# A change to a kernel

A Trainium2 kernel in raw Bass. Each change is traced through the code before it is run; then its result is given, and at the end why.

## The kernel

This version passes the check below. Parts that the changes do not touch are left out, as marked.

~~~python
from contextlib import ExitStack
import numpy as np
import concourse.bass as bass
from concourse import mybir
P = 128
F32 = mybir.dt.float32
F32R = mybir.dt.float32r
BF16 = mybir.dt.bfloat16
U8 = mybir.dt.uint8
ALU = mybir.AluOpType
ACT = mybir.ActivationFunctionType
AX_X = mybir.AxisListType.X
RMAX = bass.bass_isa.ReduceOp.max
EPS = 1e-5
QMAX = 127.0
ROUND = 12582912.0
NEG = -float(2.0 ** 100)
LORA_SCALE = 2.0
def decoder_layer(nc, x, ctxT, mask, wqT, wkT, wvT, woT, wQ, wK, wV, wO, wfcT, bfc, Afc, BfcT,
                  wpjT, bpj, Apj, BpjT, cos, sin, out):
    NB, T, D = x.shape
    QT = T // P
    KD = D // P
    H = 16
    DH = D // H
    HH = H // 2
    HI = DH // 2
    S2 = mask.shape[2]
    XD = wQ.shape[1]
    XM = XD // P
    DX = XD // H
    R = Afc.shape[0]
    F = wfcT.shape[1]
    FM = F // P
    PAIR = 2 * S2
    W = 256
    STK = 3 * DH
    SX = STK + 2
    SCALE = float(DH) ** -0.5
    XSCALE = float(DX) ** -0.5
    with ExitStack() as ctx:
        def sb(name, shape, dt=F32):
            return ctx.enter_context(nc.sbuf_tensor(name, shape, dt))
        def sem(name):
            return ctx.enter_context(nc.semaphore(name))
        bank = ctx.enter_context(nc.psum_tensor("banks", [P, 8, 512], F32))
# ... lines 47 to 52 left out
        sin_t = sb("sin_t", [P, T])
        bfc_t = sb("bfc_t", [P, FM])
# ... lines 55 to 66 stand in the diff
        st_a = sb("st_a", [P, QT, 6])
# ... lines 68 to 71 left out
        rot = sb("rot", [P, 2, 2, T])
# ... lines 73 to 80 left out
        probs = sb("probs", [P, 8, 3 * P])
# ... lines 82 to 87 left out
        x2 = sb("x2", [P, QT, D])
        st_b = sb("st_b", [P, QT, 6])
# ... lines 90 to 99 stand in the diff
        mask_bf = sb("mask_bf", [P, QT, 2, S2], BF16)
# ... lines 101 to 104 left out
        LOAD = KD * XD
        work = sb("work", [P, max(2 * LOAD, 4 * T + 16 * S2 + 3 * QT * D)])
# ... lines 107 to 112 left out
        x2b, xn_b, y = (work[:, o + j * QT * D:o + (j + 1) * QT * D].rearrange("p (q d) -> p q d", q=QT)
                        for j in range(3))
# ... lines 115 to 131 stand in the diff
        rot_dram = nc.dram_tensor("rot_dram", [2, 2, 2, P, T], F32, kind="Internal").ap()
# ... lines 133 to 144 stand in the diff
        xaT_ps, xaT_hi, xaT_lo = sem("xaT_ps"), sem("xaT_hi"), sem("xaT_lo")
        qk_ps, v_ps, v_ok = sem("qk_ps"), sem("v_ps"), sem("v_ok")
        trig, rot_ok, rot_hi, rot_lo = sem("trig"), sem("rot_ok"), sem("rot_hi"), sem("rot_lo")
        rot_st, stack_ld, shift_ld = sem("rot_st"), sem("stack_ld"), sem("shift_ld")
        s_ps, s_max = sem("s_ps"), sem("s_max")
        m_split, mT_ps, mT_ok = sem("m_split"), sem("mT_ps"), sem("mT_ok")
        st_ps, p_ok, pv_ps, causal_ok = sem("st_ps"), sem("p_ok"), sem("pv_ps"), sem("causal_ok")
        u_ok, ut_ps, rca_ok, att_ok = sem("u_ok"), sem("ut_ps"), sem("rca_ok"), sem("att_ok")
        atT_ps, att_hi, att_lo = sem("atT_ps"), sem("att_hi"), sem("att_lo")
        lna_ve, lnb_ve = sem("lna_ve"), sem("lnb_ve")
        o_ps, x1_ok = sem("o_ps"), sem("x1_ok")
        lnb_st, lnb_mv, lnb_rs, xn_b_ok = sem("lnb_st"), sem("lnb_mv"), sem("lnb_rs"), sem("xn_b_ok")
# ... lines 157 to 168 left out
        def elements(first, step):
            def run(eng):
# ... lines 171 to 176 left out
                step(NB - 1, NB - 2, None, None)
# ... lines 178 to 199 stand in the diff
            return w.rearrange("(k p) n -> p k n", p=P)
        @block.sync
        def _(sp):
# ... lines 203 to 213 stand in the diff
                sp.dma_start(x_in[:], x[n].rearrange("(q p) d -> p q d", p=P)).then_inc(x_ld, 16)
            def store_rotated(n):
                sp.wait_ge(stack_ld, 16 * STACK_DMAS * n)
                sp.sem_inc(waited_sp, 1)
                for w in range(2):
                    for piece, done in ((0, rot_hi), (1, rot_lo)):
                        sp.wait_ge(done, 2 * n + w + 1)
                        sp.sem_inc(waited_sp, 1)
                        sp.dma_start(rot_dram[w, piece].rearrange("j x t -> x j t"),
                                     rot_s[piece][:, w].bitcast(F32)).then_inc(rot_st, 16)
            def stacks(n, half):
# ... lines 225 to 227 left out
                if not (isinstance(n, int) and n == 0):
                    sp.wait_ge(st_ps, HH * (n - 1) + HH // 2 * (half + 1))
                    sp.sem_inc(waited_sp, 1)
                part = slice(half * HH // 2, (half + 1) * HH // 2)
                for w, (stack, pieces, one) in enumerate(((q_stack, 0, 2 * DH), (k_stack, DH, 0))):
                    rows = rot_dram[w].rearrange("c j (i g p) t -> p (c j i) g t", g=HH, p=2)
                    for p in range(2):
                        at = 64 * p + pieces
                        sp.dma_start(stack[at:at + 2 * DH, part, :].bitcast(F32),
                                     rows[p, :, part]).then_inc(stack_ld, 16)
                        at = 64 * p + one
                        sp.dma_start(stack[at:at + DH, part, :].bitcast(F32),
# ... lines 240 to 246 stand in the diff
                sp.dma_start(mask_u8[:], mask[b].rearrange("(q p) s -> p q s", p=P)).then_inc(mask_ld, 16)
                sp.wait_ge(s2_ps, 4 * b)
                sp.sem_inc(waited_sp, 1)
                for piece in range(2):
                    for p in range(2):
                        dst = k2[piece][64 * p:64 * p + DX, 0:XM * PAIR].bitcast(F32)
                        sp.dma_start(
                            dst.rearrange("p (m a s) -> p m a s", a=2, s=S2)[:, :, p, :],
                            k2_dram[piece, 64 * p:64 * p + DX].rearrange("p m (b s) -> p m b s", s=S2)[:, :, b, :]
# ... lines 256 to 272 stand in the diff
                    store_rotated(n)
# ... lines 274 to 291 left out
        def _(pool):
# ... lines 293 to 304 left out
            pool.memset(v_aug[:, :, :, DH:DH + 1], 1.0).then_inc(const_ok, 1)
# ... lines 306 to 345 stand in the diff
                    pool.wait_ge(ut_ps, a - 1)
                pool.tensor_tensor(rot[:, w, 0, :], tcos[:, 0, :], tsin[:, 1, :], ALU.subtract)
                pool.tensor_tensor(rot[:, w, 1, :], tcos[:, 1, :], tsin[:, 0, :], ALU.add).then_inc(rot_ok, 1)
                pool.wait_ge(rot_hi, 2 * a + w + 1)
                pool.wait_ge(rot_ok, 2 * a + w + 1)
                if w == 0 and not (isinstance(a, int) and a == 0):
                    pool.wait_ge(rot_st, 16 * 4 * a)
                pool.tensor_tensor(rot_s[1][:, w], rot[:, w], rot_s[0][:, w].bitcast(F32),
                                   ALU.subtract).then_inc(rot_lo, 1)
# ... lines 355 to 371 left out
            def residual_bias(b):
                pool.wait_ge(x2_ok, b + 1)
                pool.wait_ge(y_ok, b)
                for q in range(QT):
                    last = pool.tensor_tensor(x2b[:, q, :], x2[:, q, :], bpj_t[:], ALU.add)
# ... lines 377 to 390 stand in the diff
                    rotate(n, 0)
# ... lines 392 to 402 left out
                if A:
                    causal(a, 2)
# ... lines 405 to 417 stand in the diff
                    pool.wait_ge(y_ok, b + 1)
# ... lines 419 to 422 left out
        def _(pe):
# ... lines 424 to 427 left out
            def both(pr, *index):
# ... lines 429 to 435 stand in the diff
                        pe.wait_ge(kx_lo, n - 3)
                    for k in range(KD):
                        mm = product(bank[:, 3 + n % 4, 0:HS], both(wk2, slice(None), k, slice(m * P, m * P + P)),
                                     both(ctx_s, slice(None), k, slice(half * HS, (half + 1) * HS)),
                                     k == 0, k == KD - 1)
# ... lines 441 to 447 stand in the diff
                    n = 2 * t + half
                    if n >= 4:
                        pe.wait_ge(vx_ok, n - 3)
                    for k in range(KD):
                        mm = product(bank[0:rows, 3 + n % 4, :], both(ctx_s, slice(None), k, slice(t * P, t * P + rows)),
                                     both(wq2, slice(None), k, slice(half * 512, (half + 1) * 512)),
                                     k == 0, k == KD - 1)
# ... lines 455 to 473 stand in the diff
                    pe.wait_ge(trig, 2)
# ... lines 475 to 498 left out
            def scores(a, g, rotated):
# ... lines 500 to 513 left out
                for q in (1, 0):
                    for p in range(2):
                        rows = slice(64 * p, 64 * p + STK)
# ... lines 517 to 526 left out
            def shifted(a, g):
# ... lines 528 to 532 left out
                for k in (1, 0):
                    for p in range(2):
                        rows = slice(64 * p, 64 * p + SX)
# ... lines 536 to 538 left out
            def weigh(a, g):
# ... lines 540 to 544 left out
                dst = halves(2)[:, g % 2, :]
# ... lines 546 to 564 left out
                mm.then_inc(atT_ps, 1)
# ... lines 566 to 571 stand in the diff
                                     both(wo, slice(None), k), k == 0, k == KD - 1)
# ... lines 573 to 580 left out
            def queries(b, g):
                if g == 0:
# ... lines 583 to 588 stand in the diff
                        mm = product(halves(3 + g)[:, c, :], both(wq2, slice(None), k, slice(m * P, (m + 1) * P)),
                                     both(xbT, slice(None), k), k == 0, k == KD - 1)
                mm.then_inc(q2_ps, 1)
            def scores2(b, g):
# ... lines 593 to 598 left out
                for c in range(2):
                    m = 2 * g + c
                    dst = halves(3 + c)
# ... lines 602 to 630 left out
                mm.then_inc(c2_ps, 1)
# ... lines 632 to 637 stand in the diff
# ... lines 638 to 643 left out
            def hidden(b, g):
                if g == 0:
# ... lines 646 to 651 stand in the diff
                        mm = product(halves(3 + g)[:, c, :], both(wfc, slice(None), k, slice(m * P, (m + 1) * P)),
                                     both(xbT, slice(None), k), k == 0, k == KD - 1)
# ... lines 654 to 659 stand in the diff
# ... lines 660 to 664 left out
# ... lines 665 to 675 stand in the diff
                A, B, N, M = (e is not None for e in (a, b, n, m))
                if A:
                    rotated = n + 1 if N else a + 1
                if B:
# ... lines 680 to 686 left out
# ... lines 687 to 708 stand in the diff
# ... lines 709 to 741 left out
                if B:
# ... lines 743 to 748 stand in the diff
# ... lines 749 to 754 left out
                if A:
# ... lines 756 to 763 stand in the diff
# ... lines 764 to 783 left out
# ... lines 784 to 821 stand in the diff
# ... lines 822 to 829 left out
            def rotated(a, w):
                act.wait_ge(rot_ok, 2 * a + w + 1)
                if w == 0 and not (isinstance(a, int) and a == 0):
                    act.wait_ge(rot_st, 16 * 4 * a)
                copy(rot_s[0][:, w], rot[:, w], rot_hi)
# ... lines 835 to 838 left out
            def exponentials(a, g, rotated):
                act.wait_ge(st_ps, HH * a + g + 1)
                if g < 4:
                    if g == 0:
# ... lines 843 to 850 stand in the diff
                n = 2 * g % 8
                act.activation(probs[:, n:n + 2, :], bank[:, bk:bk + 2, P:4 * P], ACT.Exp,
                               scale=SCALE).then_inc(p_ok, 1)
            def unnormalised(a, c, rotated):
# ... lines 855 to 862 stand in the diff
                copy(attn_s[0].rearrange("p k t -> p (k t)"), bank[:, 0, :], att_hi)
# ... lines 864 to 900 left out
# ... lines 901 to 914 stand in the diff
                if A:
                    turned = n + 1 if N else a + 1
                if B:
# ... lines 918 to 934 left out
# ... lines 935 to 966 stand in the diff
# ... lines 967 to 987 left out
# ... lines 988 to 1024 stand in the diff
# ... lines 1025 to 1034 left out
                dve.tensor_scalar(rs[:], mv[:, :, 1:2], EPS, None, ALU.add).then_inc(ve_ok, 1)
            def norm(src, xn, mv, rs, sems, n):
# ... lines 1037 to 1056 left out
            def rotary(a, w):
                dve.wait_ge(qk_ps, 2 * a + w + 1)
                if w == 0:
                    if isinstance(a, int) and a == 0:
# ... lines 1061 to 1066 stand in the diff
                    dve.wait_ge(rot_ok, 2 * a + w)
                for dst, table in ((tcos, cos_t), (tsin, sin_t)):
                    last = dve.tensor_tensor(dst, halves(2 - w),
                                             table[:].rearrange("p t -> p () t").broadcast_to([P, 2, T]), ALU.mult)
                last.then_inc(trig, 1)
            def maxima(a, h):
# ... lines 1073 to 1076 left out
                dve.tensor_reduce(mneg[:, :, h % 2, h // 2], bank[:, h % 3, 0:3 * P].rearrange("p (c n) -> p c n", n=P),
                                  AX_X, ALU.max, negate=True).then_inc(s_max, 1)
# ... lines 1079 to 1099 left out
            def residual_a(a):
# ... lines 1101 to 1103 left out
                dve.tensor_tensor(x1[:], halves(0), x_res[:], ALU.add).then_inc(x1_ok, 1)
# ... lines 1105 to 1111 left out
            def statistics_b(b, n):
                dve.wait_ge(x1_ok if n == 0 else x2_ok, b + 1)
# ... lines 1114 to 1119 stand in the diff
                low(xbT[1][:].rearrange("p k t -> p (k t)"), bank[:, 7 * n, :],
# ... lines 1121 to 1124 left out
            def softmax2(b, g):
# ... lines 1126 to 1129 left out
                dve.tensor_reduce(mx2[:, r], ps, AX_X, ALU.max).then_inc(mx2_ok, 1)
# ... lines 1131 to 1146 left out
            def residual_b(b):
                dve.wait_ge(o2_ps, 4 * b + 4)
                dve.wait_ge(x2b_ok, b)
                dve.tensor_tensor(x2[:], halves(7), x1[:], ALU.add).then_inc(x2_ok, 1)
# ... lines 1151 to 1153 left out
            def result(b):
# ... lines 1155 to 1157 left out
                dve.tensor_tensor(y, halves(7), x2b, ALU.add).then_inc(y_ok, 1)
            def first():
                statistics_a(0)
# ... lines 1161 to 1173 stand in the diff
                A, B, N, M = (e is not None for e in (a, b, n, m))
                if B:
# ... lines 1176 to 1180 left out
                    mask_bias(b)
# ... lines 1182 to 1198 stand in the diff
                    softmax2(b, 1)
# ... lines 1200 to 1204 left out
                if A:
# ... lines 1206 to 1212 stand in the diff
# ... lines 1213 to 1245 left out
                if B:
                    residual_b(b)
                    statistics_b(b, 1)
# ... lines 1249 to 1264 stand in the diff
                if B:
# ... lines 1266 to 1270 left out
                if A:
# ... lines 1272 to 1279 stand in the diff
                    norm_b(a, 0)
# ... lines 1281 to 1289 left out
def rotary_tables(tokens, head_width, repeat):
    half = head_width // 2
    theta = np.float32(10000.0) ** (np.float32(-2.0) * np.arange(half, dtype=np.float32) / np.float32(head_width))
    angles = np.arange(tokens, dtype=np.float32)[None, :] * theta.astype(np.float32)[:, None]
    rows = [np.repeat(f(angles).astype(np.float32), repeat, axis=0) for f in (np.cos, np.sin)]
    return rows
def kernel(x, ctx_1024, mask_BxSxS2_bk1, L0_attn_W_q, L0_attn_W_k, L0_attn_W_v, L0_attn_W_o, L0_xattn_W_Q,
# ... lines 1297 to 1321 left out
    for name in IN_ORDER:
        a = np.ascontiguousarray(laid[name])
        arrays[f"in_{name}"] = a
        args.append(nc.dram_tensor(f"in_{name}", a.shape, mybir.dt.from_np(a.dtype), kind="ExternalInput").ap())
# ... lines 1326 to 1329 left out
~~~

## The check

Each version is built for the chip and then run in the instruction-level simulator with its race detector on. The run must end, and the outputs must be finite and agree with the reference within bounds. A version can fail by a data race, a semaphore race, a deadlock, NaN or inf, wrong values, a read of memory that it has not written, or a refusal by the build. The simulator fills memory that was never written with NaN and refuses most reads of bytes that still belong to an earlier tile.

## Change 1, to the kernel above

~~~diff
--- before.py
+++ after.py
@@ -55,12 +55,15 @@
         bpj_t = sb("bpj_t", [P, D])
         def pair(name, shape):
             return sb(name + "_hi", shape, F32R), sb(name + "_lo", shape, F32R)
-        wqkv = pair("wqkv", [P, KD, 3 * D])
-        wo = pair("wo", [P, KD, D])
-        wq2 = pair("wq2", [P, KD, XD])
-        wo2 = pair("wo2", [P, XM, D])
-        wfc = pair("wfc", [P, KD, F])
-        wpj = pair("wpj", [P, FM, D])
+        KW = (XM - 1) * PAIR + W
+        low_shapes = {"wqkv": [P, KD, 3 * D], "wo": [P, KD, D], "wq2": [P, KD, XD], "wo2": [P, XM, D],
+                      "wfc": [P, KD, F], "wpj": [P, FM, D], "q2": [P, XM, T], "k2": [P, KW]}
+        with ExitStack() as before:
+            raws = {name: before.enter_context(nc.sbuf_tensor(name + "_raw", [P, int(np.prod(shape[1:]))], F32))
+                    for name, shape in low_shapes.items()}
+        lows = {name: sb(name + "_lo", shape, F32R) for name, shape in low_shapes.items()}
+        wqkv, wo, wq2, wo2, wfc, wpj, q2, k2 = ((sb(name + "_hi", shape, F32R), lows[name])
+                                                for name, shape in low_shapes.items())
         x_in = sb("x_in", [P, QT, D])
         x_res = sb("x_res", [P, QT, D])
         xn_a = sb("xn_a", [P, QT, D])
@@ -90,10 +93,7 @@
         mv_b = sb("mv_b", [P, QT, 2])
         rs_b = sb("rs_b", [P, QT, 1])
         xbT = pair("xbT", [P, KD, T])
-        q2 = pair("q2", [P, XM, T])
         hid = q2
-        KW = (XM - 1) * PAIR + W
-        k2 = pair("k2", [P, KW])
         v2w = sb("v2", [P, XD])
         v2 = v2w[0:S2]
         mask_u8 = sb("mask_u8", [P, QT, S2], U8)
@@ -115,17 +115,21 @@
         NS = NB * S2
         HS = NS // 2
         VT = -(-NS // P)
-        raw = [work[:, 0:LOAD], work[:, LOAD:2 * LOAD]]
         wk2 = [v[:].rearrange("p m t -> p (m t)").rearrange("p (k n) -> p k n", k=KD) for v in q2]
         ctx_s = [v[:, 0:KD * NS].rearrange("p (k n) -> p k n", k=KD) for v in k2]
-        KG = KD * F // NS
-        k_stage = [[v[:].rearrange("p k n -> p (k n)")[:, 0:KG * NS].rearrange("p (m n) -> p m n", n=NS) for v in pr]
-                   for pr in (wfc, wpj, wo2)]
-        lora_b = probs[0:R].rearrange("p a b -> p (a b)")[:, 0:F]
-        v_stage = [v2w[:], rot[:].rearrange("p a b t -> p (a b t)")] + [
-            probs[:].rearrange("p a b -> p (a b)")[:, r * XD:(r + 1) * XD] for r in (1, 2)]
-        VR = len(v_stage)
-        wmax = sb("wmax", [P, 2])
+        k_slots = []
+        for m in range(3):
+            k_slots.append([work[:, (2 * m + c) * NS:(2 * m + c + 1) * NS].bitcast(F32R) for c in range(2)])
+        for m in range(3):
+            k_slots.append([v[:].rearrange("p k n -> p (k n)")[:, m * NS:(m + 1) * NS] for v in wo2])
+        for m in range(2):
+            k_slots.append([probs[:].rearrange("p a b -> p (a b)")[:, (2 * m + c) * NS:(2 * m + c + 1) * NS].bitcast(F32R)
+                            for c in range(2)])
+        K_GROUP = [0, 0, 0, 1, 1, 1, 2, 2]
+        K_STORES = [16 * 2 * K_GROUP.count(g) for g in range(3)]
+        v_stage = [work[:, t * XD:(t + 1) * XD] for t in range(4)] + [v2w[:]]
+        lora_b, lora_a = (raws["q2"][0:R, r * F:(r + 1) * F] for r in range(2))
+        wmax = sb("wmax", [P, 2, 2])
         wscale = sb("wscale", [P, 2])
         winv = sb("winv", [P, 2])
         k2_dram = nc.dram_tensor("k2_dram", [2, P, XM, NS], F32, kind="Internal").ap()
@@ -133,12 +137,15 @@
         v2_dram = nc.dram_tensor("v2_dram", [NS, XD], F32, kind="Internal").ap()
         block = ctx.enter_context(nc.Block())
         const_ld, const_ok, k2_zero = sem("const_ld"), sem("const_ok"), sem("k2_zero")
-        raw_ld = [sem(f"raw{r}_ld") for r in range(2)] + [sem(f"raw{r}_reld") for r in range(2)]
-        w_hi, w_lo = sem("w_hi"), sem("w_lo")
-        kx_ps, kx_hi, kx_lo, kx_st = sem("kx_ps"), sem("kx_hi"), sem("kx_lo"), sem("kx_st")
-        vx_ps, vx_ok, vx_st = sem("vx_ps"), sem("vx_ok"), [sem(f"vx_st{r}") for r in range(VR)]
-        lora_up_ld, lora_down_ld, lora_ps = sem("lora_up_ld"), sem("lora_down_ld"), sem("lora_ps")
-        wmax_ok, wmax_all, wstep = sem("wmax_ok"), sem("wmax_all"), sem("wstep")
+        weights = ("qkv", "ctx", "wk", "wv", "wo", "fc", "pj", "wo2", "wq")
+        w_ld = [sem(f"{w}_ld") for w in weights]
+        w_hi = [sem(f"{w}_hi") for w in weights]
+        w_lo = [sem(f"{w}_lo") for w in weights]
+        kx_ps, kx_hi, kx_lo, kx_st = sem("kx_ps"), sem("kx_hi"), sem("kx_lo"), [sem(f"kx_st{g}") for g in range(3)]
+        vx_ps, vx_ok, vx_st = sem("vx_ps"), sem("vx_ok"), sem("vx_st")
+        lora_ld, lora_rows_ld, up_ps, down_ps, lora_add = sem("lora_ld"), sem("lora_rows_ld"), sem("up_ps"), sem("down_ps"), sem("lora_add")
+        wmax_ok, wmax_all = sem("wmax_ok"), sem("wmax_all")
+        wstep = [sem("fc_step"), sem("pj_step")]
         waited_sp, waited_dve, waited_pool = sem("waited_sp"), sem("waited_dve"), sem("waited_pool")
         x_ld, xres_ld = sem("x_ld"), sem("xres_ld")
         lna_st, lna_mv, lna_rs, xn_a_ok = sem("lna_st"), sem("lna_mv"), sem("lna_rs"), sem("xn_a_ok")
@@ -178,22 +185,17 @@
                 step(None, NB - 1, None, None)
             return run
         STACK_DMAS = 16
-        QKV_W, WK_W, CTX_W, WV_W, WO_W, WO2_W, FC_W, WQ_W, PJ_W = range(9)
-        K_GROUPS = [(g, min(KG, XM - g)) for g in range(0, XM, KG)]
+        QKV_W, CTX_W, WK_W, WV_W, WO_W, FC_W, PJ_W, WO2_W, WQ_W = range(9)
         split_to = [[v[:].rearrange("p k n -> p (k n)") for v in wqkv],
-                    [v.rearrange("p k n -> p (k n)") for v in wk2],
-                    [v[:, 0:KD * NS] for v in k2]] + [
-                    [v[:].rearrange("p k n -> p (k n)") for v in pr] for pr in (wq2, wo, wo2, wfc, wq2, wpj)]
-        raw_of = [raw[k % 2][:, 0:split_to[k][0].shape[1]] for k in range(9)]
-        V_STORES = [16 * len(range(r, VT, VR)) for r in range(VR)]
+                    [v[:, 0:KD * NS] for v in k2],
+                    [v.rearrange("p k n -> p (k n)") for v in wk2]] + [
+                    [v[:].rearrange("p k n -> p (k n)") for v in pr] for pr in (wq2, wo, wfc, wpj, wo2, wq2)]
+        raw_of = [raws[name][:, 0:pieces[1].shape[1]] for name, pieces in
+                  zip(("wqkv", "k2", "q2", "wq2", "wo", "wfc", "wpj", "wo2", "wq2"), split_to)]
         RAW_DMAS = [3, 1, 1, 1, 1, 1, 1, 1, 1]
-        raw_sem = [raw_ld[k] if k < 2 else raw_ld[2 + k % 2] for k in range(9)]
-        raw_count = [16 * RAW_DMAS[k] if k < 2 else 16 * (k // 2) for k in range(9)]
         def load_raw(eng, k, *views):
-            if k >= 2:
-                eng.wait_ge(w_lo, k - 1)
             for dst, src in views:
-                eng.dma_start(dst, src).then_inc(raw_sem[k], 16)
+                eng.dma_start(dst, src).then_inc(w_ld[k], 16)
         def tiles(k, n):
             return raw_of[k].rearrange("p (k n) -> p k n", n=n)
         def rows(w):
@@ -203,11 +205,27 @@
             sp.dma_start(x_in[:], x[0].rearrange("(q p) d -> p q d", p=P)).then_inc(x_ld, 16)
             load_raw(sp, QKV_W, *[(tiles(QKV_W, 3 * D)[:, :, j * D:(j + 1) * D], rows(w))
                               for j, w in enumerate((wqT, wkT, wvT))])
-            load_raw(sp, WK_W, (tiles(WK_W, XD), rows(wK)))
             sp.dma_start(cos_t[:], cos).then_inc(const_ld, 16)
             sp.dma_start(sin_t[:], sin).then_inc(const_ld, 16)
+            load_raw(sp, CTX_W, (tiles(CTX_W, NS), rows(ctxT)))
+            load_raw(sp, WK_W, (tiles(WK_W, XD), rows(wK)))
+            load_raw(sp, WV_W, (tiles(WV_W, XD), rows(wV)))
+            load_raw(sp, WO_W, (tiles(WO_W, D), rows(woT)))
+            load_raw(sp, FC_W, (tiles(FC_W, F), rows(wfcT)))
+            load_raw(sp, PJ_W, (tiles(PJ_W, D), rows(wpjT)))
             sp.dma_start(bfc_t[:], bfc).then_inc(const_ld, 16)
             sp.dma_start(bpj_t[:], bpj.broadcast_to([P, D])).then_inc(const_ld, 16)
+            sp.dma_start(x2[0:R, 0, :], Afc).then_inc(lora_ld, 16)
+            sp.dma_start(x2[0:R, 1, :], BpjT).then_inc(lora_ld, 16)
+            def store_keys(m):
+                sp.wait_ge(kx_lo, 2 * m + 2)
+                for piece in range(2):
+                    sp.dma_start(k2_dram[piece, :, m, :], k_slots[m][piece].bitcast(F32)).then_inc(kx_st[K_GROUP[m]], 16)
+            def later_weights():
+                sp.wait_ge(kx_st[1], K_STORES[1])
+                load_raw(sp, WO2_W, (tiles(WO2_W, D), rows(wO)))
+                sp.wait_ge(vx_ps, 2 * VT)
+                load_raw(sp, WQ_W, (tiles(WQ_W, XD), rows(wQ)))
             def load_x(n):
                 sp.wait_ge(xn_a_ok, n)
                 sp.sem_inc(waited_sp, 1)
@@ -240,7 +258,8 @@
                                      rows[p, 0:DH, part]).then_inc(stack_ld, 16)
             def context(b):
                 if isinstance(b, int) and b == 0:
-                    sp.wait_ge(kx_st, 16 * 2 * len(K_GROUPS))
+                    for g in range(3):
+                        sp.wait_ge(kx_st[g], K_STORES[g])
                     sp.wait_ge(k2_zero, 1)
                 sp.wait_ge(mask_ok, b)
                 sp.sem_inc(waited_sp, 1)
@@ -256,17 +275,20 @@
                         ).then_inc(k2_ld, 16)
             def context_values(b):
                 if isinstance(b, int) and b == 0:
-                    for r in range(VR):
-                        sp.wait_ge(vx_st[r], V_STORES[r])
-                    sp.wait_ge(lora_ps, 2)
+                    sp.wait_ge(vx_st, 16 * VT)
                 sp.wait_ge(c2_ps, 4 * b)
                 sp.sem_inc(waited_sp, 1)
                 sp.dma_start(v2, v2_dram.rearrange("(b s) n -> b s n", s=S2)[b]).then_inc(v2_ld, 16)
             def first():
                 load_x(1)
                 store_rotated(0)
+                for m in range(3):
+                    store_keys(m)
                 stacks(0, 0)
                 stacks(0, 1)
+                for m in range(3, XM):
+                    store_keys(m)
+                later_weights()
                 store_rotated(1)
             def step(a, b, n, m):
                 if n is not None and b is not None:
@@ -306,40 +328,24 @@
             pool.memset(k_stack[:].bitcast(F32), 1.0).then_inc(const_ok, 1)
             def quantiser(n):
                 pool.wait_ge(wmax_ok, n + 1)
-                pool.partition_all_reduce(wmax[:, 1:2], wmax[:, 0:1], P, RMAX).then_inc(wmax_all, 1)
-                pool.wait_ge(wstep, 6 * n + 1)
-            def start_b():
-                def store_keys(c):
-                    m, count = K_GROUPS[c]
-                    pool.wait_ge(kx_lo, 2 * (m + count))
-                    for piece in range(2):
-                        pool.dma_start(k2_dram[piece, :, m:m + count, :],
-                                       k_stage[c][piece][:, 0:count].bitcast(F32)).then_inc(kx_st, 16)
-                def store_values(t):
-                    rows_t = min(P, NS - t * P)
-                    pool.wait_ge(vx_ok, 2 * t + 2)
-                    pool.dma_start(v2_dram[t * P:t * P + rows_t, :], v_stage[t % VR][0:rows_t]).then_inc(vx_st[t % VR], 16)
-                load_raw(pool, WO_W, (tiles(WO_W, D), rows(woT)))
-                pool.dma_start(x2[0:R, 0, :], Afc).then_inc(lora_up_ld, 16)
-                pool.dma_start(lora_b, BfcT).then_inc(lora_up_ld, 16)
-                load_raw(pool, WO2_W, (tiles(WO2_W, D), rows(wO)))
-                load_raw(pool, FC_W, (tiles(FC_W, F), rows(wfcT)))
-                store_keys(0)
-                store_values(0)
-                quantiser(0)
-                store_values(1)
-                for c in range(1, len(K_GROUPS)):
-                    store_keys(c)
-                for t in range(2, VT):
-                    store_values(t)
+                pool.partition_all_reduce(wmax[:, n, 1:2], wmax[:, n, 0:1], P, RMAX).then_inc(wmax_all, 1)
+            def lora_rows():
+                pool.wait_ge(kx_ps, 2 * XM)
+                pool.dma_start(lora_b, BfcT).then_inc(lora_rows_ld, 16)
+                pool.dma_start(lora_a, Apj).then_inc(lora_rows_ld, 16)
+            def store_values(t):
+                rows_t = min(P, NS - t * P)
+                pool.wait_ge(vx_ok, 2 * t + 2)
+                pool.dma_start(v2_dram[t * P:t * P + rows_t, :], v_stage[t][0:rows_t]).then_inc(vx_st, 16)
+            def clear_keys():
+                pool.wait_ge(vx_ps, 2 * VT)
                 for v in k2:
                     last = pool.memset(v[:].bitcast(F32), 0.0)
                 last.then_inc(k2_zero, 1)
-                pool.dma_start(x2[0:R, 1, :], BpjT).then_inc(lora_down_ld, 16)
-                pool.wait_ge(vx_st[0], V_STORES[0])
-                pool.dma_start(v2[0:R, :], Apj).then_inc(lora_down_ld, 16)
-                load_raw(pool, WQ_W, (tiles(WQ_W, XD), rows(wQ)))
-                load_raw(pool, PJ_W, (tiles(PJ_W, D), rows(wpjT)))
+            def split_lo(k):
+                pool.wait_ge(w_hi[k], 1)
+                pool.tensor_tensor(split_to[k][1], raw_of[k], split_to[k][0].bitcast(F32),
+                                   ALU.subtract).then_inc(w_lo[k], 1)
             def rotate(a, w):
                 pool.wait_ge(trig, 2 * a + w + 1)
                 if w == 0 and not (isinstance(a, int) and a < 2):
@@ -377,14 +383,17 @@
                 last.then_inc(x2b_ok, 1)
             def first():
                 inverse_deviation(rs_a, lna_ve, lna_rs, 0)
-                load_raw(pool, CTX_W, (tiles(CTX_W, NS), rows(ctxT)))
-                load_raw(pool, WV_W, (tiles(WV_W, XD), rows(wV)))
                 rotate(0, 0)
                 rotate(0, 1)
                 inverse_deviation(rs_a, lna_ve, lna_rs, 1)
+                quantiser(0)
+                lora_rows()
+                quantiser(1)
                 rotate(1, 0)
                 rotate(1, 1)
-                start_b()
+                for t in range(VT):
+                    store_values(t)
+                clear_keys()
             def step(a, b, n, m):
                 A, B, N, M = (e is not None for e in (a, b, n, m))
                 if B and N:
@@ -405,13 +414,15 @@
                     causal(a, 3)
                 if M:
                     inverse_deviation(rs_a, lna_ve, lna_rs, m)
+                if A and not B:
+                    split_lo(FC_W)
                 if A:
                     for g in range(4, HH):
                         causal(a, g)
                 if B:
                     residual_bias(b)
                 if A and not B:
-                    quantiser(1)
+                    split_lo(PJ_W)
                 if A:
                     inverse_deviation(rs_b, lnb_ve, lnb_rs, 2 * a)
                 if B:
@@ -429,7 +440,8 @@
                 return [v[index] for v in pr]
             def keys(m):
                 if m == 0:
-                    pe.wait_ge(w_lo, CTX_W + 1)
+                    pe.wait_ge(w_lo[CTX_W], 1)
+                    pe.wait_ge(w_lo[WK_W], 1)
                 for half in range(2):
                     n = 2 * m + half
                     if n >= 4:
@@ -441,7 +453,7 @@
                     mm.then_inc(kx_ps, 1)
             def values2(t):
                 if t == 0:
-                    pe.wait_ge(w_lo, WV_W + 1)
+                    pe.wait_ge(w_lo[WV_W], 1)
                     pe.wait_ge(kx_lo, 2 * XM)
                 rows = min(P, NS - t * P)
                 for half in range(2):
@@ -455,19 +467,20 @@
                     mm.then_inc(vx_ps, 1)
             def lora_up():
                 pe.wait_ge(vx_ok, 2 * VT)
-                pe.wait_ge(lora_up_ld, 16 * 2)
-                for k in range(KD):
-                    for half in range(2):
-                        mm = pe.matmul(bank[:, 3 + 2 * k + half, :], x2[0:R, 0, k * P:(k + 1) * P],
-                                       lora_b[:, half * 512:(half + 1) * 512], start=True, stop=True)
-                mm.then_inc(lora_ps, 1)
+                pe.wait_ge(lora_ld, 16 * 2)
+                pe.wait_ge(lora_rows_ld, 16 * 2)
+                for c in range(4):
+                    k, half = divmod(c, 2)
+                    pe.matmul(bank[:, 3 + c, :], x2[0:R, 0, k * P:(k + 1) * P], lora_b[:, half * 512:(half + 1) * 512],
+                              start=True, stop=True).then_inc(up_ps, 1)
             def lora_down():
-                pe.wait_ge(lora_down_ld, 16 * 2)
-                pe.wait_ge(wstep, 6)
-                for m in range(FM):
-                    mm = pe.matmul(bank[:, 3 + m // 2, (m % 2) * D:(m % 2 + 1) * D], v2[0:R, m * P:(m + 1) * P],
-                                   x2[0:R, 1, :], start=True, stop=True)
-                mm.then_inc(lora_ps, 1)
+                for c in range(4):
+                    pe.wait_ge(lora_add, c + 1)
+                    for j in range(2):
+                        m = 2 * c + j
+                        mm = pe.matmul(bank[:, 3 + c, j * D:(j + 1) * D], lora_a[:, m * P:(m + 1) * P], x2[0:R, 1, :],
+                                       start=True, stop=True)
+                    mm.then_inc(down_ps, 1)
             def transpose_a(a):
                 pe.wait_ge(xn_a_ok, a + 1)
                 if isinstance(a, int) and a == 1:
@@ -566,6 +579,8 @@
             def output_a(a):
                 pe.wait_ge(att_hi, a + 1)
                 pe.wait_ge(att_lo, a + 1)
+                if isinstance(a, int) and a == 0:
+                    pe.wait_ge(w_lo[WO_W], 1)
                 for q in range(QT):
                     for k in range(KD):
                         mm = product(halves(0)[:, q, :], both(attn_s, slice(None), k, slice(q * P, (q + 1) * P)),
@@ -583,6 +598,8 @@
                     pe.wait_ge(xbT_hi, 2 * b + 1)
                     pe.wait_ge(xbT_lo, 2 * b + 1)
                     pe.wait_ge(gl_ok, 4 * b)
+                    if isinstance(b, int) and b == 0:
+                        pe.wait_ge(w_lo[WQ_W], 1)
                 for c in range(2):
                     m = 2 * g + c
                     for k in range(KD):
@@ -632,6 +649,8 @@
             def output2(b, g):
                 if g == 0:
                     pe.wait_ge(y_ok, b)
+                    if isinstance(b, int) and b == 0:
+                        pe.wait_ge(w_lo[WO2_W], 1)
                 pe.wait_ge(c2_hi, 4 * b + g + 1)
                 pe.wait_ge(c2_lo, 4 * b + g + 1)
                 for c in range(2):
@@ -646,6 +665,8 @@
                     pe.wait_ge(xbT_hi, 2 * b + 2)
                     pe.wait_ge(xbT_lo, 2 * b + 2)
                     pe.wait_ge(c2_lo, 4 * b + 4)
+                    if isinstance(b, int) and b == 0:
+                        pe.wait_ge(w_lo[FC_W], 1)
                 for c in range(2):
                     m = 2 * g + c
                     for k in range(KD):
@@ -654,6 +675,8 @@
                 mm.then_inc(fc_ps, 1)
             def project_down(b, g):
                 pe.wait_ge(hid_lo, 4 * b + g + 1)
+                if g == 0 and isinstance(b, int) and b == 0:
+                    pe.wait_ge(w_lo[PJ_W], 1)
                 for c in range(2):
                     m = 2 * g + c
                     for q in range(QT):
@@ -665,11 +688,15 @@
             def first():
                 pe.wait_ge(const_ok, 7)
                 transpose_a(0)
-                pe.wait_ge(w_lo, QKV_W + 1)
+                pe.wait_ge(w_lo[QKV_W], 1)
                 project(0, 0)
                 project(0, 1)
                 project_v(0)
+                for pr in range(4):
+                    keys(pr)
                 transpose_a(1)
+                for pr in range(4, XM):
+                    keys(pr)
                 project(1, 0)
                 project(1, 1)
             def step(a, b, n, m):
@@ -687,22 +714,18 @@
                     scores2(b, 0)
                     queries(b, 3)
                 if A and not B:
-                    for pr in range(XM):
-                        keys(pr)
+                    values2(0)
+                    values2(1)
                 if A:
                     scores(a, 0, rotated)
                 if B:
                     scores2(b, 1)
                 if A:
                     scores(a, 1, rotated)
-                if A and not B:
-                    values2(0)
                 if B:
                     transpose2(b, 0)
                 if A:
                     scores(a, 2, rotated)
-                if A and not B:
-                    values2(1)
                 if B:
                     weigh2(b, 0)
                     scores2(b, 2)
@@ -743,6 +766,7 @@
                     weigh2(b, 3)
                 if A and not B:
                     lora_up()
+                    lora_down()
                 if B:
                     output2(b, 3)
                 if A:
@@ -756,8 +780,6 @@
                     shifted(a, 4)
                     shifted(a, 5)
                     weigh(a, 1)
-                    if not B:
-                        lora_down()
                     shifted(a, 6)
                 if B:
                     hidden(b, 0)
@@ -784,38 +806,31 @@
                 if B:
                     for g in range(4):
                         project_down(b, g)
-                if A and not B:
-                    pe.wait_ge(w_lo, PJ_W + 1)
             elements(first, step)(pe)
         @block.scalar
         def _(act):
             def split_hi(k):
-                act.wait_ge(raw_sem[k], raw_count[k])
-                if k == WQ_W:
-                    act.wait_ge(vx_ps, 2 * VT)
-                if k == WO2_W:
-                    act.wait_ge(kx_st, 16 * 2 * len(K_GROUPS))
                 if k == FC_W:
-                    act.wait_ge(wstep, 6)
-                if k == PJ_W:
-                    act.wait_ge(wstep, 12)
-                act.activation(split_to[k][0], raw_of[k], ACT.Copy).then_inc(w_hi, 1)
+                    act.wait_ge(lora_add, 4)
+                elif k == PJ_W:
+                    act.wait_ge(lora_add, 8)
+                else:
+                    act.wait_ge(w_ld[k], 16 * RAW_DMAS[k])
+                act.activation(split_to[k][0], raw_of[k], ACT.Copy).then_inc(w_hi[k], 1)
             def keys(m):
                 for half in range(2):
                     n = 2 * m + half
                     act.wait_ge(kx_ps, n + 1)
-                    act.activation(k_stage[m // KG][0][:, m % KG, half * HS:(half + 1) * HS], bank[:, 3 + n % 4, 0:HS],
+                    act.activation(k_slots[m][0][:, half * HS:(half + 1) * HS], bank[:, 3 + n % 4, 0:HS],
                                    ACT.Copy).then_inc(kx_hi, 1)
             def values2(t):
                 rows = min(P, NS - t * P)
-                if t == 1:
-                    act.wait_ge(rot_lo, 4)
-                if t >= VR:
-                    act.wait_ge(vx_st[t % VR], 16 * (t // VR))
+                if t == 0:
+                    act.wait_ge(kx_st[0], K_STORES[0])
                 for half in range(2):
                     n = 2 * t + half
                     act.wait_ge(vx_ps, n + 1)
-                    act.activation(v_stage[t % VR][0:rows, half * 512:(half + 1) * 512], bank[0:rows, 3 + n % 4, :],
+                    act.activation(v_stage[t][0:rows, half * 512:(half + 1) * 512], bank[0:rows, 3 + n % 4, :],
                                    ACT.Copy).then_inc(vx_ok, 1)
             def copy(dst, src, done):
                 act.activation(dst, src, ACT.Copy).then_inc(done, 1)
@@ -843,8 +858,7 @@
                         act.wait_ge(pv_ps, 4 * a)
                         act.wait_ge(rot_ok, 2 * rotated)
                         if isinstance(a, int) and a == 0:
-                            for r in range(2, VR):
-                                act.wait_ge(vx_st[r], V_STORES[r])
+                            act.wait_ge(kx_st[2], K_STORES[2])
                 else:
                     act.wait_ge(pv_ps, 4 * a + g // 2 - 1)
                 bk = shifted_banks(a, g)[1]
@@ -855,8 +869,6 @@
                 act.wait_ge(pv_ps, 4 * a + 2 * c + 2)
                 if c == 0:
                     act.wait_ge(rot_lo, 2 * rotated)
-                    if isinstance(a, int) and a == 0:
-                        act.wait_ge(vx_st[1], V_STORES[1])
                 copy(unnorm[:, 2 * c:2 * c + 2], halves(2), u_ok)
             def attention_hi(a):
                 act.wait_ge(atT_ps, a + 1)
@@ -901,14 +913,20 @@
             def first():
                 xaT_part(0)
                 split_hi(QKV_W)
+                split_hi(CTX_W)
                 split_hi(WK_W)
                 rotated(0, 0)
                 rotated(0, 1)
                 values(0)
+                keys(0)
+                keys(1)
+                split_hi(WV_W)
+                keys(2)
+                keys(3)
                 xaT_part(1)
-                split_hi(CTX_W)
-                rotated(1, 0)
-                rotated(1, 1)
+                for pr in range(4, XM):
+                    keys(pr)
+                split_hi(WO_W)
                 act.wait_ge(const_ld, 16 * 4)
             def step(a, b, n, m):
                 A, B, N, M = (e is not None for e in (a, b, n, m))
@@ -935,32 +953,29 @@
                     exponentials2(b, 3)
                     context_hi(b, 2)
                 if A and not B:
-                    for pr in range(XM // 2):
-                        keys(pr)
-                    split_hi(WV_W)
-                    split_hi(WO_W)
-                    for pr in range(XM // 2, XM):
-                        keys(pr)
-                    for t in range(VT):
+                    values2(0)
+                    rotated(1, 0)
+                    values2(1)
+                    rotated(1, 1)
+                    for t in range(2, VT):
                         values2(t)
+                    split_hi(WO2_W)
                 if B:
                     probabilities2(b, 3)
                 if A:
                     maxima(a)
                 if B:
                     context_hi(b, 3)
-                if A and not B:
-                    split_hi(WO2_W)
                 if A:
                     for g in range(2):
                         exponentials(a, g, turned)
                 if A and not B:
-                    split_hi(FC_W)
+                    split_hi(WQ_W)
                 if A:
                     for g in range(2, 4):
                         exponentials(a, g, turned)
                 if A and not B:
-                    split_hi(WQ_W)
+                    split_hi(FC_W)
                 if B:
                     xbT_part(b, 1)
                 if A:
@@ -988,37 +1003,41 @@
         @block.vector
         def _(dve):
             def split_lo(k):
-                dve.wait_ge(w_hi, k + 1)
+                dve.wait_ge(w_hi[k], 1)
                 dve.tensor_tensor(split_to[k][1], raw_of[k], split_to[k][0].bitcast(F32),
-                                  ALU.subtract).then_inc(w_lo, 1)
+                                  ALU.subtract).then_inc(w_lo[k], 1)
             def largest(n, k):
-                dve.wait_ge(raw_sem[k], raw_count[k])
-                dve.tensor_reduce(wmax[:, 0:1], raw_of[k], AX_X, ALU.max,
+                dve.wait_ge(w_ld[k], 16)
+                dve.tensor_reduce(wmax[:, n, 0:1], raw_of[k], AX_X, ALU.max,
                                   apply_absolute_value=True).then_inc(wmax_ok, 1)
             def scale(n, k):
                 dve.wait_ge(wmax_all, n + 1)
-                dve.tensor_scalar(wscale[:, n:n + 1], wmax[:, 1:2], 1.0 / QMAX, None, ALU.mult).then_inc(wstep, 1)
-                dve.wait_ge(wstep, 6 * n + 1)
-                dve.reciprocal(winv[:, n:n + 1], wscale[:, n:n + 1]).then_inc(wstep, 1)
+                dve.tensor_scalar(wscale[:, n:n + 1], wmax[:, n, 1:2], 1.0 / QMAX, None, ALU.mult).then_inc(wstep[n], 1)
+                dve.wait_ge(wstep[n], 1)
+                dve.reciprocal(winv[:, n:n + 1], wscale[:, n:n + 1]).then_inc(wstep[n], 1)
             def quantise(n, k, part):
                 w = raw_of[k]
-                dve.wait_ge(wstep, 6 * n + 2 + part)
+                dve.wait_ge(wstep[n], 2 + part)
                 if part == 0:
-                    dve.tensor_scalar(w, w, winv[:, n:n + 1], ROUND, ALU.mult, ALU.add).then_inc(wstep, 1)
+                    dve.tensor_scalar(w, w, winv[:, n:n + 1], ROUND, ALU.mult, ALU.add).then_inc(wstep[n], 1)
                 elif part == 1:
-                    dve.tensor_scalar(w, w, ROUND, QMAX, ALU.subtract, ALU.min).then_inc(wstep, 1)
+                    dve.tensor_scalar(w, w, ROUND, QMAX, ALU.subtract, ALU.min).then_inc(wstep[n], 1)
                 else:
-                    dve.tensor_scalar(w, w, -QMAX - 1.0, wscale[:, n:n + 1], ALU.max, ALU.mult).then_inc(wstep, 1)
+                    dve.tensor_scalar(w, w, -QMAX - 1.0, wscale[:, n:n + 1], ALU.max, ALU.mult).then_inc(wstep[n], 1)
             def add_lora(n, k):
-                w = raw_of[k]
-                dve.wait_ge(wstep, 6 * n + 5)
-                dve.wait_ge(lora_ps, n + 1)
-                dve.scalar_tensor_tensor(out=w, in0=bank[:, 3:7, :].rearrange("p b n -> p (b n)"), scalar=LORA_SCALE,
-                                         in1=w, op0=ALU.mult, op1=ALU.add).then_inc(wstep, 1)
+                for c in range(4):
+                    w = raw_of[k][:, c * 512:(c + 1) * 512]
+                    if c == 0:
+                        dve.wait_ge(wstep[n], 5)
+                    dve.wait_ge((up_ps, down_ps)[n], c + 1)
+                    dve.scalar_tensor_tensor(out=w, in0=bank[:, 3 + c, :], scalar=LORA_SCALE, in1=w,
+                                             op0=ALU.mult, op1=ALU.add).then_inc(lora_add, 1)
             def keys(m):
                 for half in range(2):
                     n = 2 * m + half
-                    hi, lo = (v[:, m % KG, half * HS:(half + 1) * HS] for v in k_stage[m // KG])
+                    hi, lo = (v[:, half * HS:(half + 1) * HS] for v in k_slots[m])
+                    if m == 6 and half == 0:
+                        dve.wait_ge(rot_ok, 2)
                     dve.wait_ge(kx_hi, n + 1)
                     dve.tensor_tensor(lo, bank[:, 3 + n % 4, 0:HS], hi.bitcast(F32), ALU.subtract).then_inc(kx_lo, 1)
             def statistics(src, st, mv, rs, sems, ve_ok, n):
@@ -1061,6 +1080,8 @@
                         dve.wait_ge(const_ld, 16 * 4)
                     else:
                         dve.wait_ge(rot_ok, 2 * a)
+                        if isinstance(a, int) and a == 1:
+                            dve.wait_ge(kx_st[2], K_STORES[2])
                     if not (isinstance(a, int) and a < 2):
                         dve.wait_ge(pv_ps, 4 * (a - 1))
                 else:
@@ -1114,6 +1135,8 @@
                 statistics(x1 if n == 0 else x2, st_b, mv_b, rs_b, sems_b, lnb_ve, 2 * b + n)
             def norm_b(b, n):
                 dve.wait_ge(xbT_ps, 2 * b + n)
+                if n == 0 and isinstance(b, int) and b == 0:
+                    dve.wait_ge(vx_st, 16 * VT)
                 norm(x1 if n == 0 else x2, xn_b, mv_b, rs_b, sems_b, 2 * b + n)
             def xbT_part(b, n):
                 dve.wait_ge(xbT_hi, 2 * b + n + 1)
@@ -1161,13 +1184,25 @@
                 norm_a(0)
                 xaT_part(0)
                 split_lo(QKV_W)
+                rotary(0, 0)
+                split_lo(CTX_W)
+                rotary(0, 1)
                 split_lo(WK_W)
-                rotary(0, 0)
-                rotary(0, 1)
                 statistics_a(1)
+                keys(0)
+                keys(1)
                 norm_a(1)
+                keys(2)
+                split_lo(WV_W)
+                keys(3)
                 xaT_part(1)
-                split_lo(CTX_W)
+                keys(4)
+                keys(5)
+                largest(0, FC_W)
+                keys(6)
+                keys(7)
+                split_lo(WO_W)
+                largest(1, PJ_W)
                 rotary(1, 0)
                 rotary(1, 1)
             def step(a, b, n, m):
@@ -1182,17 +1217,10 @@
                     for g in range(3):
                         queries(b, g)
                     softmax2(b, 0)
-                if A and not B:
-                    for pr in range(XM // 2):
-                        keys(pr)
-                    split_lo(WV_W)
-                    split_lo(WO_W)
-                    for pr in range(XM // 2, XM):
-                        keys(pr)
                 if A:
                     maxima(a, 0)
                 if A and not B:
-                    largest(0, FC_W)
+                    scale(0, FC_W)
                 if B:
                     sums2(b, 0)
                     queries(b, 3)
@@ -1206,7 +1234,7 @@
                     maxima(a, 4)
                     maxima(a, 5)
                 if A and not B:
-                    scale(0, FC_W)
+                    scale(1, PJ_W)
                 if B:
                     context_lo(b, 0)
                     softmax2(b, 2)
@@ -1249,16 +1277,13 @@
                     norm_b(b, 1)
                     xbT_part(b, 1)
                 if A and not B:
+                    split_lo(WO2_W)
                     add_lora(0, FC_W)
-                    split_lo(WO2_W)
-                    split_lo(FC_W)
                 if M:
                     statistics_a(m)
                     norm_a(m)
                 if A and not B:
                     split_lo(WQ_W)
-                    largest(1, PJ_W)
-                    scale(1, PJ_W)
                     for part in range(3):
                         quantise(1, PJ_W, part)
                     add_lora(1, PJ_W)
@@ -1272,8 +1297,6 @@
                     attention_lo(a)
                 if B:
                     hidden_lo(b, 2)
-                if A and not B:
-                    split_lo(PJ_W)
                 if A:
                     residual_a(a)
                     statistics_b(a, 0)
~~~

### Trace

1. The hunks in order.
   - Allocation: `raws` are allocated inside `before`, released, and followed by `lows` of the same shapes. `q2` and `k2` move there.
   - Staging: `k_slots` lie in `work`, `wo2` and `probs`; `v_stage` in `work` and `v2w`; `lora_b` and `lora_a` in the q2 raw; `wmax` has two column pairs.
   - Semaphores: one load/hi/lo trio per weight, three `kx_st`, one `vx_st`, plus `up_ps`, `down_ps`, `lora_add` and two `wstep`.
   - SP: it loads seven of the nine weights, stores the keys, then runs `later_weights`.
   - Pool: `quantiser`, `lora_rows`, `store_values`, `clear_keys`, and `split_lo` for FC and PJ.
   - PE: keys move into `first`, `lora_down` moves up to follow `lora_up`, and there is a wait per weight.
   - ACT and DVE: reordered splits, keys and values; the LoRA addition runs in four chunks.

2. Sizes. The halves and the stated layouts give T=256, D=256, XM=FM=8 and F=XD=1024. Five `v_stage` entries need VT at most 5, so NS at most 640. The three slots in `wo2` need 3*NS <= 2048, and the four probs pieces need 4*NS <= 3072; both hold at 640. The `work` slots take 6*NS = 3840 of at least 4096 columns, and the value stages take exactly 4*1024. `K_GROUP` has eight entries for eight slots, which gives 96, 96 and 64 as the three totals. The input shapes that fix S2 are not printed. Space scarcely grows, since the raws are released before the lows. About 23 more semaphores are added; the full count is not printed.

3. Does raw over lo lose data? Each raw has the bytes of its `_lo`, in the same order and sizes. ACT reads raw and raises `w_hi[k]`. Only then does DVE or Pool run `split_to[k][1] = raw - hi` elementwise at the same address. PE waits for `w_lo[k]`. Both views are 4 bytes wide. This closes.

4. Do the first waits complete? DVE `rotary(0, 1)` needs `rot_ok` 1 from Pool, and Pool then needs `rot_hi` 1, which ACT gives after three splits whose loads SP issued at the start. PE `keys(0)` waits for the CTX and WK lo. At n=4 PE needs `kx_lo` 1, at n=7 it needs 4, and DVE `keys(0)`, `keys(1)` supply 4. At n=15 it needs 12, from `keys(5)`. `norm_a(1)` needs Pool's second inverse, which follows `rotate(0, 1)`; ACT's `rotated(0, 1)` precedes its keys. No cycle here.

5. Slots in `probs`. The new DVE wait `rot_ok` 2 before m=6, and `kx_st[2]` before `rotary(1, 0)`, suggest that tcos and tsin lie there (the view lines are left out). ACT writes slot 6 hi with no such wait of its own, but it has already run `rotated(0, 1)`, which waits for `rot_ok` 2. `exponentials` waits for `kx_st[2]` 64. This closes.

6. Slots in `work`. ACT `values2(0)` waits for `kx_st[0]` 96, the whole total of slots 0 to 2. `norm_b(0, 0)` waits for `vx_st` 80 before it reuses the stage. In the passing code both raw halves filled `work` until the PJ split near the end of this step, so element 0 had no earlier user there. `v2w` is covered by `context_values` with the same total.

7. Could ACT and Pool block each other through the delayed `rotated(1, 0)`? ACT first needs `vx_ps` 2; PE reaches `values2(0)` after `project(1, 1)` and needs `kx_lo` 16, which DVE finishes before `rotary(1, 0)`. DVE then needs `kx_st[2]`, and SP stores slots 3 to 7 after stacks 0, before `later_weights`. Pool before `rotate(1, 0)` needs `wmax_ok` 2 and `kx_ps` 16, both produced without Pool. `rotary(1, 1)` needs `rot_ok` 3 only. It advances.

8. SP blocks on `vx_ps` 10 before `store_rotated(1)`. ACT runs `values2(4)` before its `maxima(a)`, so PE must produce those values without anything derived from these maxima; the needed stacks 0 are already loaded. The values are therefore independent of SP's step. The exact PE places of `values2(2)` to `values2(4)` are left out.

9. ACT lost its `rot_lo` 4 wait at values tile 1. Is `unnorm`, probably in `rot`, now early? `unnormalised` waits for `rot_lo` 2*`rotated`. The guards `if B and N` on Pool's later rotations indicate that the first step has n=1 with b None, hence `rotated` = 2 and a wait of 4. The call itself is left out. The removed `vx_st[1]` wait guarded a stage that `rot` no longer holds.

10. Weight reuse. `later_weights` loads WO2 after `kx_st[1]` 96 and WQ after `vx_ps` 10, so staged keys and WV readers are done. `lora_rows` overwrites the q2 lo after `kx_ps` 16, when all WK readers have finished. `clear_keys` waits for all context matmuls. Every DMA total is waited for in full, so no partial count of 16 is relied on; the Trainium skill's page "DMA: Bandwidth & Descriptors" makes only the full count meaningful.

11. LoRA. Chunk c=2k+half writes bank 3+c; DVE adds columns c*512, which is k*1024+half*512. For down, m=2c and 2c+1 fill the same 512 columns. PE `lora_down` chunk c waits for `lora_add` c+1, so DVE has left that bank. The second pass waits for `down_ps` c+1 and brings `lora_add` to 8. ACT takes 4 for FC and 8 for PJ. `wstep[n]` counts 1, 2, then 3, 4, 5, given the hidden `quantise(0)`.

12. Does PE stall DVE? `lora_down` now waits for `add_lora(0)`, which needs `up_ps` and `w_hi[WO2]`; ACT gives the latter before `maxima`. Hidden DVE lines before that addition cannot be checked. Pool `split_lo(FC)` waits for ACT, which precedes exponentials 4; causals 0 to 3 come earlier. The place of ACT's PJ split is left out.

13. Banks 3 to 6 at the end: the removed final PE wait protected them. `queries(0, 0)` waits for `xbT_lo` 1, produced by DVE after `add_lora(1)`. The page "PSUM — Partial Sum Buffer" calls the VectorE queue strict FIFO, so the reads are finished. `project_v(0)` before `keys(0)` uses an unprinted bank; the B work uses 3 to 6 in steady state.

14. Weighed: no certain fault was found. The riskiest new access is the in-place reuse of `work` for values, closed by `act.wait_ge(kx_st[0], K_STORES[0])` and `dve.wait_ge(vx_st, 16 * VT)`. The remaining risk is a cycle or a bank use in the unprinted lines. The forecast is a pass.

Verdict before the run: it passes the check (chance of passing: 77 in 100).

### Result

The version passed the check. It also gave the right result on a Trainium2 chip.

## Why change 1 passed

A near version failed with a data race:

~~~text
RaceCondition: Single-core race (core 0)
WRITE(work) without proper synchronization with prior op READ(work) that updates vx_st to 48, but this WRITE only waited on vx_st >= 0. The prior op is SDMA packets on SWDGE queue 0 (qPoolDynamic) engines 0,1,2,3,4,5,6,7,8,9,10,11,12,13,14,15 (#4 on engine 0).
Prior Instruction I-502 :  PL DMACopy wait:S[vx_ok]>=6 out=[dt.float32@v2_dram_set+262144:[[1024, 128], [1, 1024]]] in=[dt.float32@work_set+2048:[[4096, 128], [1, 1024]]] queue=qPoolDynamic mode=Copy oob_is_err=True cce_op=AluOpType.bypass single_packet=False ant_dge_precooked=False  update:S[vx_st]+=16
[cut]
~~~

From that version to this one:

~~~diff
--- before.py
+++ after.py
@@ -1136,4 +1136,6 @@
             def norm_b(b, n):
                 dve.wait_ge(xbT_ps, 2 * b + n)
+                if n == 0 and isinstance(b, int) and b == 0:
+                    dve.wait_ge(vx_st, 16 * VT)
                 norm(x1 if n == 0 else x2, xn_b, mv_b, rs_b, sems_b, 2 * b + n)
             def xbT_part(b, n):
~~~

The easiest place to break is the first write of element 0 into `work`. The change makes `v_stage` four slices `work[:, t * XD:(t + 1) * XD]` plus `v2w[:]`. Pool stores them with `pool.dma_start(v2_dram[...], v_stage[t][0:rows_t]).then_inc(vx_st, 16)`, and those DMAs read `work` after Pool has moved on. `x2b`, `xn_b` and `y` are views of the same tensor.

The line that keeps it right is `dve.wait_ge(vx_st, 16 * VT)` in `norm_b` for b = 0, n = 0, ahead of `norm(...)` into `xn_b`. The near version differs only by lacking it. Its message fits tile t = 2: wait `vx_ok` >= 6 is 2*2+2, source offset 2048 is 2*1024, destination offset 262144 is 256 rows of 1024, and the third store brings `vx_st` to 48. The writer had "only waited on vx_st >= 0". The writing instruction is cut off; it is likely the norm into `xn_b`, because the repair puts the wait just before it, though the offset `o` is not printed.

The rule comes from the message: a compute write by another engine needs a wait that covers the completion of the DMA still reading those bytes. The skill's DMA page agrees that only the full count means the transfer is done. Waiting for the total also avoids reading a partial count of several DMAs on one semaphore.

The trace in hindsight. The forecast was right, and step 6 decided it by naming the wait that the near version lacks.

Step 7 has two false phrases, both harmless. "both produced without Pool": `wmax_ok` 2 and `kx_ps` 16 do rest on earlier Pool work, because `keys(6)` waits for `rot_ok` 2 and `transpose_a(1)` needs Pool's second inverse. That work precedes the quantisers in Pool's order, so no cycle forms. "needs rot_ok 3 only": `rotary(1, 1)` also waits for `qk_ps` 4.

Step 6 is also loose about the old code: the half of `work` that held the WQ raw (`raw[1]`) was free after `split_lo(WQ_W)`, before the PJ split. That is harmless here.

The 80 in step 6 and the 10 in steps 8 and 10 assume VT = 5, which is not printed. Steps 8, 9, 12 and 13 left doubts on unprinted lines; the pass shows no deadlock or reported race there. Step 9's n = 1 was inferred.

To carry over. When a staging buffer for outgoing DMAs moves into a work area, find the first compute write that reuses that area and check that it waits for the full completion total of every store reading it.
